# A change to a kernel

A Trainium2 kernel in raw Bass. Each change is traced through the code before it is run; then its result is given, and at the end why.

## The inputs

From the reference program:

~~~python
kernel_name = 'mk_conv_seq_d1_conv_nchw256_r2_2ba782'
_drawn_inputs = setup_inputs
def setup_inputs(seed: int=0):
    np.random.seed(seed)
    _w = jnp.asarray
    def _rec_inputs():
        import jax
        import jax.numpy as jnp
        _gk = jax.random.key(seed)
        x = -0.0002928 + 1 * jax.random.normal(jax.random.fold_in(_gk, 1), (4, 128, 32, 32), jnp.float32)
        return x
    x = _rec_inputs()
    def _L0_conv_setup():
        import jax, jax.numpy as jnp
        import numpy as np
        GN_GROUPS = 8
        GN_EPS = 1e-05
        def _group_norm(x, w, b):
            B, C, H, W = x.shape
            g = x.reshape(B, GN_GROUPS, C // GN_GROUPS, H * W)
            mean = g.mean(axis=(2, 3), keepdims=True)
            var = g.var(axis=(2, 3), keepdims=True)
            g = (g - mean) * jax.lax.rsqrt(var + GN_EPS)
            h = g.reshape(B, C, H * W)
            return h * w[None, :, None] + b[None, :, None]
        key = jax.random.key(seed)
        ks = jax.random.split(key, 11)
        B, C, H, W = (4, 128, 32, 32)
        s = 1.0 / np.sqrt(C)
        inp = {'x': jax.random.normal(ks[0], (B, C, H, W), dtype=jnp.float32), 'gn_w': jnp.ones((C,), jnp.float32), 'gn_b': jnp.zeros((C,), jnp.float32), 'qw': jax.random.normal(ks[1], (C, C), jnp.float32) * s, 'qb': jnp.zeros((C,), jnp.float32), 'kw': jax.random.normal(ks[2], (C, C), jnp.float32) * s, 'kb': jnp.zeros((C,), jnp.float32), 'vw': jax.random.normal(ks[3], (C, C), jnp.float32) * s, 'vb': jnp.zeros((C,), jnp.float32), 'pw': jax.random.normal(ks[4], (C, C), jnp.float32) * s, 'pb': jnp.zeros((C,), jnp.float32)}
        return inp
    _L0_conv_all = _L0_conv_setup()
    _L0_conv_in = {k: v for k, v in _L0_conv_all.items() if k in ('gn_w', 'gn_b', 'qw', 'qb', 'kw', 'kb', 'vw', 'vb', 'pw', 'pb')}
    del _L0_conv_all
    return {'x': x, 'L0_conv_gn_w': _L0_conv_in['gn_w'], 'L0_conv_gn_b': _L0_conv_in['gn_b'], 'L0_conv_qw': _L0_conv_in['qw'], 'L0_conv_qb': _L0_conv_in['qb'], 'L0_conv_kw': _L0_conv_in['kw'], 'L0_conv_kb': _L0_conv_in['kb'], 'L0_conv_vw': _L0_conv_in['vw'], 'L0_conv_vb': _L0_conv_in['vb'], 'L0_conv_pw': _L0_conv_in['pw'], 'L0_conv_pb': _L0_conv_in['pb']}
def setup_inputs(seed=0):
    import zlib
    import numpy as np
    out = dict(_drawn_inputs(seed))
    spreads = {'L0_conv_gn_w': (1.0, 0.2),
     'L0_conv_gn_b': (0.0, 0.1),
     'L0_conv_qb': (0.0, 0.734),
     'L0_conv_kb': (0.0, 0.8),
     'L0_conv_vb': (0.0, 0.1),
     'L0_conv_pb': (0.0, 0.1)}
    factors = {}
    for name, (base, spread) in spreads.items():
        noise = np.random.default_rng([zlib.crc32(name.encode()), seed]).standard_normal(out[name].shape)
        drawn = base * np.exp(spread * noise) if base else spread * noise
        out[name] = jnp.asarray(drawn.astype(out[name].dtype))
    for name, factor in factors.items():
        out[name] = (out[name] * factor).astype(out[name].dtype)
    return out
~~~

## The kernel

This version passes the check below. Parts that the changes do not touch are left out, as marked.

~~~python
from contextlib import ExitStack
import concourse.bass as bass
from concourse import mybir
from concourse.alu_op_type import AluOpType as ALU
F32 = mybir.dt.float32
F32R = mybir.dt.float32r
ACT = mybir.ActivationFunctionType
P = 128
Q = 32
NQ = P // Q
GROUPS = 8
# ... lines 12 to 19 stand in the diff
    KT = N // P
    CQ = GC * Q
    HALVES = N // BANK
    PT = KT // 2
    VP = len(VSPLIT)
    VFIRST = [sum(VSPLIT[:k]) for k in range(VP)]
    SCALE = float(C) ** -0.5
# ... lines 27 to 36 stand in the diff
    assert B == 4 and C == P and HALVES == 2 and CH == 8 and KT == CH and sum(VSPLIT) == KT
    with ExitStack() as ctx:
        def sb(name, shape, dt=F32):
            return ctx.enter_context(nc.sbuf_tensor(name, shape, dt))
        def psum(name, shape):
# ... lines 42 to 47 stand in the diff
        GNW, GNB, QB, KB, VB, PB = range(6)
        ident = sb("ident", [P, P])
        group_mean = sb("group_mean", [P, P])
        deviation = sb("deviation", [P, P])
        minus_half = sb("minus_half", [P, 1])
        warm = sb("warm", [P, 1])
        wa_hi = sb("wa_hi", [P, P], F32R)
        wa_lo = sb("wa_lo", [P, P], F32R)
        wpv = sb("wpv", [P, P + 3])
        g_bias = wpv[:, P + 1:P + 2]
        row_const = wpv[:, P + 2:P + 3]
        out_bias = sb("out_bias", [P, 1])
        bn = sb("bn", [P, HALVES, 6])
        chan = sb("chan", [P, 2])
        neg_mean = sb("neg_mean", [P, 1])
        cvar = sb("cvar", [P, 1])
        gvar = sb("gvar", [P, 1])
        rstd = sb("rstd", [P, 1])
        gscale = sb("gscale", [P, 1])
        gshift = sb("gshift", [P, 1])
        h = sb("h", [P, N])
        h_hi = sb("h_hi", [P, 2, N], F32R)
        h_lo = sb("h_lo", [P, 2, N], F32R)
        g_hi = sb("g_hi", [P, N], F32R)
        g_lo = sb("g_lo", [P, N], F32R)
        v = sb("v", [P, 3, KT, P])
# ... lines 74 to 94 stand in the diff
        bn_ready, chan_ready, dmean_psum, neg_mean_ready = map(sem, ("bn_ready", "chan_ready", "dmean_psum", "neg_mean_ready"))
        cvar_ready, gvar_psum, gvar_ready, rstd_ready = map(sem, ("cvar_ready", "gvar_psum", "gvar_ready", "rstd_ready"))
        gscale_ready, gshift_ready = map(sem, ("gscale_ready", "gshift_ready"))
        h0_ready = [sem(f"h0_ready{f}") for f in range(HALVES)]
        h_ready, h_hi_ready, h0_lo_ready, h_lo_ready = map(sem, ("h_ready", "h_hi_ready", "h0_lo_ready", "h_lo_ready"))
# ... lines 100 to 181 stand in the diff
                if b == 0:
                    pe.wait_ge(h0_lo_ready, f + 1)
                else:
                    pe.wait_ge(h_lo_ready, b)
                pe.matmul(to, wa_hi[:, :], h_lo[:, b % 2, cs], start=False, stop=True).then_inc(g_psum, 1)
            def value_tiles(b, k):
                if b == 0 and k == 0:
# ... lines 189 to 196 stand in the diff
                        pe.wait_ge(h0_ready[1], 1)
                    pe.wait_ge(v_ready, VP * b + k)
                    pe.wait_ge(row_ready, VP * b + k)
                for u in range(VSPLIT[k]):
                    t = VFIRST[k] + u
                    last = pe.matmul(A1[:, PW1 * u:PW1 * (u + 1)], h[:, P * t:P * (t + 1)], wpv[:, 0:PW1], start=True, stop=True)
                last.then_inc(v_psum, 1)
            def scores(c):
                b, i = c // CH, c % CH
                if c == 0:
# ... lines 207 to 209 left out
                    pe.wait_ge(h_hi_ready, HALVES)
                    pe.wait_ge(h0_lo_ready, HALVES)
                elif i == 0 or c == 1 or i == GC:
                    half = 2 if i == GC else 1
                    pe.wait_ge(g_hi_ready, HALVES * b + half)
                    pe.wait_ge(g_lo_ready, HALVES * b + half)
                if c > 1:
                    pe.wait_ge(rowmin_ready, c - 1)
                qs = slice(P * i, P * (i + 1))
                for f in range(HALVES):
                    ks = slice(BANK * f, BANK * (f + 1))
                    pe.matmul(S[:, c % 2, ks], g_hi[:, qs], h_hi[:, b % 2, ks], start=True, stop=False)
                    pe.matmul(S[:, c % 2, ks], g_hi[:, qs], h_lo[:, b % 2, ks], start=False, stop=False)
                for f in range(HALVES):
# ... lines 224 to 277 stand in the diff
                b, i = c // CH, c % CH
                scores(c)
                if i == 0:
                    value_tiles(b, 1)
                    if b < L:
                        group_deviations(b + 1)
                if i == 1:
                    project_g(b, 1)
                    if b < L:
# ... lines 287 to 306 stand in the diff
                act.wait_ge(gshift_ready, b + 1)
                if b > 1:
                    act.wait_ge(scores_psum, CH * (b - 1))
                cs = slice(BANK * f0, BANK * f1)
                act.activation(h_hi[:, b % 2, cs], x_sb[:, b, cs], ACT.Identity, bias=gshift[:, :], scale=gscale[:, :])\
                   .then_inc(h_hi_ready, f1 - f0)
            def normalize(b):
                act.wait_ge(v_psum, VP * b)
                act.activation(h[:, :], x_sb[:, b, :], ACT.Identity, bias=gshift[:, :], scale=gscale[:, :]).then_inc(h_ready, 1)
            def round_g(b, f):
                act.wait_ge(g_psum, HALVES * b + f + 1)
                if b > 0:
                    act.wait_ge(scores_psum, CH * (b - 1) + GC * (f + 1))
                if b == 0 and f == 0:
# ... lines 321 to 328 stand in the diff
                act.activation(g_hi[:, 0:P], ACC[:, 0, 0:P], ACT.Identity, bias=g_bias).then_inc(g0_hi_first, 1)
            def copy_v(b, k):
                act.wait_ge(v_psum, VP * b + k + 1)
                if b > 2:
                    act.wait_ge(part_done, CH * (b - 2))
                n = VSPLIT[k]
# ... lines 335 to 359 stand in the diff
            for c in range(STEPS):
                b, i = c // CH, c % CH
                if i == 0:
                    copy_v(b, 1)
                if i == 1:
                    round_g(b, 1)
                if i == 2:
                    copy_v(b, 2)
                if i == 3 and b < L:
# ... lines 369 to 382 stand in the diff
                if b == 0:
                    dve.wait_ge(x0_loaded[f], 16)
                else:
                    dve.wait_ge(x1_loaded if b == 1 else xs_loaded, 16)
                    dve.wait_ge(chan_ready, b)
                dve.bn_stats(bn[:, f, :], x_sb[:, b, BANK * f:BANK * (f + 1)]).then_inc(bn_ready, 1)
            def channel_stats(b):
                dve.wait_ge(bn_ready, HALVES * (b + 1))
                if b > 0:
                    dve.wait_ge(dmean_psum, b)
                    dve.wait_ge(cvar_ready, b)
                    dve.wait_ge(neg_mean_ready, b)
                dve.bn_aggr(chan[:, :], bn[:, :, :].rearrange("p a b -> p (a b)")).then_inc(chan_ready, 1)
            def channel_vars(b):
# ... lines 397 to 400 left out
                dve.scalar_tensor_tensor(cvar[:, :], A0[:, 0:1], A0[:, 0:1], chan[:, 1:2], ALU.mult, ALU.add).then_inc(cvar_ready, 1)
                dve.tensor_tensor(neg_mean[:, :], A0[:, 0:1], chan[:, 0:1], ALU.subtract).then_inc(neg_mean_ready, 1)
            def group_var(b):
# ... lines 404 to 406 left out
                dve.tensor_scalar(gvar[:, :], A0[:, 2:3], EPS, None, ALU.add).then_inc(gvar_ready, 1)
            def shift(b):
                dve.wait_ge(gscale_ready, b + 1)
                dve.wait_ge(neg_mean_ready, b + 1)
                if b > 1:
                    dve.wait_ge(h_ready, b - 1)
                    dve.wait_ge(h_hi_ready, HALVES * b)
                if b == 1:
                    dve.wait_ge(h0_ready[1], 1)
                    dve.wait_ge(h_hi_ready, HALVES)
                dve.scalar_tensor_tensor(gshift[:, :], neg_mean[:, :], gscale[:, :], cols[:, GNB:GNB + 1], ALU.mult, ALU.add)\
                   .then_inc(gshift_ready, 1)
            def split_h0(f):
                dve.wait_ge(h0_ready[f], 1)
                dve.wait_ge(h_hi_ready, f + 1)
                cs = slice(BANK * f, BANK * (f + 1))
                dve.tensor_tensor(h_lo[:, 0, cs], h[:, cs], h_hi[:, 0, cs].bitcast(F32), ALU.subtract).then_inc(h0_lo_ready, 1)
            def split_g(b, f):
                dve.wait_ge(g_hi_ready, HALVES * b + f + 1)
                cs = slice(BANK * f, BANK * (f + 1))
                if b == 0 and f == 0:
# ... lines 428 to 435 stand in the diff
                dve.scalar_tensor_tensor(g_lo[:, 0:P], ACC[:, 0, 0:P], g_bias, g_hi[:, 0:P].bitcast(F32), ALU.add, ALU.subtract)\
                   .then_inc(g0_lo_first, 1)
            def row_terms(b, k):
                n, t0 = VSPLIT[k], VFIRST[k]
                tiles = A1[:, 0:PW1 * n].rearrange("p (t c) -> p t c", t=n)
                dve.wait_ge(v_ready, VP * b + k + 1)
                if b > 1:
                    dve.wait_ge(rowmin_ready, CH * (b - 1))
                dve.tensor_scalar(row_term[:, b % 2, t0:t0 + n], tiles[:, :, P], row_const, None, ALU.add).then_inc(row_ready, 1)
            def drain_scores(c):
                b, i = c // CH, c % CH
                dve.wait_ge(scores_psum, c + 1)
# ... lines 448 to 483 stand in the diff
            channel_stats(0)
            channel_vars(0)
            group_var(0)
            half_stats(1, 0)
            dve.wait_ge(wa_hi_ready, 1)
            dve.scalar_tensor_tensor(wa_lo[:, :], product_a, -SCALE, wa_hi[:, :].bitcast(F32), ALU.mult, ALU.subtract)\
               .then_inc(wa_lo_ready, 1)
            dve.wait_ge(cols_loaded, 16)
            shift(0)
            cs0 = slice(0, BANK)
            dve.wait_ge(gshift_ready, 1)
            dve.tensor_scalar(h[:, cs0], x_sb[:, 0, cs0], gscale[:, :], gshift[:, :], ALU.mult, ALU.add).then_inc(h0_ready[0], 1)
            split_h0(0)
# ... lines 497 to 506 stand in the diff
                    channel_vars(b + 1)
                if i == 2 and b < L:
# ... lines 509 to 521 stand in the diff
                    split_g(b, 1)
                if i == 2:
                    row_terms(b, 2)
                if i == 6 and b < L:
                    split_g(b + 1, 0)
                if i == 7 and b < L:
                    row_terms(b + 1, 0)
                if i == 7 and b < L - 1:
# ... lines 530 to 542 stand in the diff
                pool.wait_ge(gvar_ready, b + 1)
                if b == 1:
                    pool.wait_ge(h0_ready[0], 1)
                    pool.wait_ge(h_hi_ready, HALVES)
                if b > 1:
                    pool.wait_ge(h_ready, b - 1)
                    pool.wait_ge(h_hi_ready, HALVES * b)
                pool.tensor_tensor(rstd[:, :], gvar[:, :], minus_half[:, :], ALU.pow).then_inc(rstd_ready, 1)
                pool.wait_ge(rstd_ready, b + 1)
                pool.tensor_tensor(gscale[:, :], rstd[:, :], cols[:, GNW:GNW + 1], ALU.mult).then_inc(gscale_ready, 1)
            def split_h(b):
                pool.wait_ge(h_ready, b)
                pool.wait_ge(h_hi_ready, HALVES * (b + 1))
# ... lines 556 to 565 stand in the diff
                               pattern=[[-1, P]], channel_multiplier=1).then_inc(ident_ready, 1)
            gm = group_mean[:, :].rearrange("p (g c) -> p g c", g=GROUPS)
            pool.memset(group_mean[:, :], 1.0 / CPG).then_inc(gm_ready, 1)
            pool.wait_ge(gm_ready, 1)
            pool.affine_select(out=gm, in_=gm, compare_op=ALU.is_ge, fill=0.0, base=0,
# ... lines 571 to 576 left out
            pool.tensor_tensor(deviation[:, :], ident[:, :], group_mean[:, :], ALU.subtract).then_inc(dev_ready, 1)
            pool.wait_ge(half_ready, 1)
            pool.wait_ge(cols_loaded, 16)
            group_scale(0)
            pool.wait_ge(gshift_ready, 1)
            pool.tensor_scalar(h[:, BANK:N], x_sb[:, 0, BANK:N], gscale[:, :], gshift[:, :], ALU.mult, ALU.add)\
                .then_inc(h0_ready[1], 1)
            for c in range(STEPS):
# ... lines 585 to 595 stand in the diff
    import concourse.bacc as bacc
    from concourse.bass_utils import run_bass_kernel_spmd
    B, C, H, W = x.shape
    given = {
        "x": np.asarray(x).reshape(B, C, H * W),
        "vectors": np.stack([L0_conv_gn_w, L0_conv_gn_b, L0_conv_qb, L0_conv_kb, L0_conv_vb, L0_conv_pb], axis=1),
        "weights": np.stack([L0_conv_qw, L0_conv_kw, np.transpose(L0_conv_pw), L0_conv_vw]),
# ... lines 603 to 605 left out
    ins = {n: nc.dram_tensor(n, a.shape, mybir.dt.from_np(a.dtype), kind="ExternalInput").ap()
           for n, a in arrays.items()}
    out = nc.dram_tensor("out", arrays["x"].shape, F32, kind="ExternalOutput").ap()
    build(nc, **ins, out=out)
    got = run_bass_kernel_spmd(nc, [arrays], core_ids=[0])
    return got.results[0]["out"].reshape(B, C, H, W)
~~~

## The check

Each version is built for the chip and then run in the instruction-level simulator with its race detector on. The run must end, and the outputs must be finite and agree with the reference within bounds. A version can fail by a data race, a semaphore race, a deadlock, NaN or inf, wrong values, a read of memory that it has not written, or a refusal by the build. The simulator fills memory that was never written with NaN and refuses most reads of bytes that still belong to an earlier tile.

## Change 1, to the kernel above

~~~diff
--- before.py
+++ after.py
@@ -12,8 +12,10 @@
 EPS = 1e-5
 BANK = 512
 GC = 4
+VSPLIT = (3, 3, 2)
+SETS = (2, 2, 4, 4, 4, 4, 4, 4, 2, 2)
+FIRST_UNIT_STEPS = (3, 5, 7, 9)
 LAG = 7
-VSPLIT = (3, 3, 2)
 def build(nc, x, vectors, weights, out):
     B, C, N = x.shape
     CH = N // P
@@ -27,10 +29,11 @@
     CPG = C // GROUPS
     STEPS = B * CH
     L = B - 1
-    NG = STEPS // GC
-    MOVED_GROUPS = NG - 1
-    DIRECT = GC * MOVED_GROUPS
-    UNITS = GC * MOVED_GROUPS
+    NS = len(SETS)
+    LS = NS - 1
+    FIRST = [sum(SETS[:k]) for k in range(NS)]
+    DIRECT = FIRST[LS]
+    SPREAD_BY_DMA = NS - 2
     UW = 2 * CQ
     PN = 2 * P
     PW1 = P + 1
@@ -42,6 +45,22 @@
             return ctx.enter_context(nc.psum_tensor(name, shape, F32))
         def sem(name):
             return ctx.enter_context(nc.semaphore(name))
+        def set_of(c):
+            n = max(k for k in range(NS) if FIRST[k] <= c)
+            return n, c - FIRST[n]
+        def is_direct(c):
+            return c < SETS[0] or c >= DIRECT
+        def direct_number(c):
+            return c if c < SETS[0] else c - DIRECT + SETS[0]
+        def columns(n):
+            b, i = FIRST[n] // CH, FIRST[n] % CH
+            return b, slice(P * i, P * (i + SETS[n]))
+        def divided_in(c):
+            for n in range(1, NS):
+                last = FIRST[n] - 1
+                if c == (FIRST_UNIT_STEPS[last] + (2 if n == 1 else 1) if last < GC else last + LAG + 1):
+                    return n - 1
+            return None
         w_in = sb("w_in", [P, 4, P])
         QW, KW, PW, VW = range(4)
         cols = sb("cols", [P, 6])
@@ -74,21 +93,25 @@
         row_term = sb("row_term", [P, 2, CH])
         s_sb = sb("s_sb", [P, 3, N])
         rowmin = sb("rowmin", [P, CH])
-        den = sb("den", [P, CH])
-        rden = sb("rden", [P, CH])
-        pT = sb("pT", [P, 2, NQ, KT, CQ])
-        blocks = [sb("blocks0", [P, NQ, KT, GC, Q]), sb("blocks1", [P, NQ, KT, GC, Q])]
+        den = sb("den", [P, 2, GC])
+        rden = sb("rden", [P, 2, GC])
+        rden_rows = sb("rden_rows", [GC, 2, P])
+        rden_bc = sb("rden_bc", [P, 2, BANK])
+        xb = sb("xb", [P, B, N])
+        pT = sb("pT", [P, 2, GC * N])
+        blocks = sb("blocks", [P, 2, GC * N])
         x_sb = sb("x_sb", [P, B, N])
-        pair_T = sb("pair_T", [P, 2, KT, 2, P])
+        pair_T = sb("pair_T", [P, KT, 2, P])
+        row_store = nc.dram_tensor("row_store", [SPREAD_BY_DMA, BANK], F32, kind="Internal").ap()
         S = psum("S", [P, 2, N])
         ACC = psum("ACC", [P, 2, BANK])
         A0 = psum("A0", [P, BANK])
         A1 = psum("A1", [P, BANK])
-        pair_out = [ACC[:, 1, 0:PN], S[:, 1, 0:PN]]
+        sums = [A0[:, 0:PN]] + [ACC[:, n % 2, 0:P * SETS[n]] for n in range(1, LS)] + [S[:, 1, 0:PN]]
         PROD_V, PROD_ROW, PROD_G, PROD_C, PROD_B = 0, P, P + 1, P + 2, P + 3
         product_a = S[:, 0, 0:P]
         x0_loaded = [sem(f"x0_loaded{f}") for f in range(HALVES)]
-        x1_loaded, xs_loaded, w_loaded, cols_loaded = map(sem, ("x1_loaded", "xs_loaded", "w_loaded", "cols_loaded"))
+        x1_loaded, xs_loaded, w_loaded, w_vp_loaded, cols_loaded = map(sem, ("x1_loaded", "xs_loaded", "w_loaded", "w_vp_loaded", "cols_loaded"))
         ident_ready, gm_ready, dev_ready, half_ready = map(sem, ("ident_ready", "gm_ready", "dev_ready", "half_ready"))
         prod_psum, wa_hi_ready, wa_lo_ready = map(sem, ("prod_psum", "wa_hi_ready", "wa_lo_ready"))
         wpv_ready, bias_ready = map(sem, ("wpv_ready", "bias_ready"))
@@ -100,82 +123,108 @@
         g0_hi_first, g0_lo_first = map(sem, ("g0_hi_first", "g0_lo_first"))
         g_psum, g_hi_ready, g_lo_ready = map(sem, ("g_psum", "g_hi_ready", "g_lo_ready"))
         v_psum, v_ready, row_ready = map(sem, ("v_psum", "v_ready", "row_ready"))
+        xb_ready = sem("xb_ready")
         scores_psum, rowmin_ready, probs_ready, blocks_ready = map(sem, ("scores_psum", "rowmin_ready", "probs_ready", "blocks_ready"))
         moved = [[sem(f"moved{k}_{a}") for a in range(NQ)] for k in range(2)]
         MOVED = 16 * NQ
         part_done = sem("part_done")
-        rden_ready, normed_ready = map(sem, ("rden_ready", "normed_ready"))
-        out_ready, stored = map(sem, ("out_ready", "stored"))
-        tp_psum, pair_done = map(sem, ("tp_psum", "pair_done"))
+        rden_ready, rows_psum, rows_ready, rows_stored, rows_spread = map(sem, ("rden_ready", "rows_psum", "rows_ready", "rows_stored", "rows_spread"))
+        bc_psum, bc_ready = map(sem, ("bc_psum", "bc_ready"))
+        normed_ready, out_ready, tail_out_ready, stored = map(sem, ("normed_ready", "out_ready", "tail_out_ready", "stored"))
+        tp_psum = sem("tp_psum")
         pair_ready = [sem(f"pair_ready{f}") for f in range(HALVES)]
-        pair_out_ready = sem("pair_out_ready")
+        def moved_view(n):
+            return pT[:, n % 2, 0:SETS[n] * N].rearrange("p (a t n) -> p a t n", a=NQ, t=KT)
+        def blocks_view(n):
+            return blocks[:, n % 2, 0:SETS[n] * N].rearrange("p (j t c q) -> p j t c q", j=NQ, t=KT, c=SETS[n])
         block = ctx.enter_context(nc.Block())
         @block.sync
         def _(sp):
-            def move_group(g):
-                sp.wait_ge(blocks_ready, GC * (g + 1))
-                if g > 1:
-                    sp.wait_ge(part_done, GC * (g - 1))
+            def move_set(n):
+                sp.wait_ge(blocks_ready, FIRST[n + 1] - SETS[0])
+                if n > 2:
+                    sp.wait_ge(part_done, FIRST[n - 1])
                 for a in range(NQ):
                     for j in range(NQ):
-                        sp.dma_start(pT[Q * j:Q * (j + 1), g % 2, a].rearrange("p t n -> p (t n)"),
-                                     blocks[g % 2][Q * a:Q * (a + 1), j].rearrange("p t c q -> p (t c q)"))\
-                          .then_inc(moved[g % 2][a], 16)
-            def store_group(g):
-                sp.wait_ge(out_ready, g + 1)
-                b, f = g // 2, g % 2
-                sp.dma_start(out[b, :, BANK * f:BANK * (f + 1)], x_sb[:, b, BANK * f:BANK * (f + 1)]).then_inc(stored, 16)
+                        sp.dma_start(moved_view(n)[Q * j:Q * (j + 1), a].rearrange("p t n -> p (t n)"),
+                                     blocks_view(n)[Q * a:Q * (a + 1), j].rearrange("p t c q -> p (t c q)"))\
+                          .then_inc(moved[n % 2][a], 16)
+            def spread_rows(n):
+                sp.wait_ge(rows_ready, n + 1)
+                sp.dma_start(row_store[n, 0:P * SETS[n]].rearrange("(c q) -> c q", q=P), rden_rows[0:SETS[n], n % 2, :])\
+                  .then_inc(rows_stored, 16)
+                sp.wait_ge(rows_stored, 16 * (n + 1))
+                if n > 1:
+                    sp.wait_ge(out_ready, n - 1)
+                sp.dma_start(rden_bc[:, n % 2, 0:P * SETS[n]], row_store[n:n + 1, 0:P * SETS[n]].to_broadcast([P, P * SETS[n]]))\
+                  .then_inc(rows_spread, 16)
+            def store_set(n):
+                if n < SPREAD_BY_DMA:
+                    sp.wait_ge(out_ready, n + 1)
+                else:
+                    sp.wait_ge(tail_out_ready, n - SPREAD_BY_DMA + 1)
+                b, cs = columns(n)
+                sp.dma_start(out[b, :, cs], xb[:, b, cs]).then_inc(stored, 16)
             for f in range(HALVES):
                 cs = slice(BANK * f, BANK * (f + 1))
                 sp.dma_start(x_sb[:, 0, cs], x[0, :, cs]).then_inc(x0_loaded[f], 16)
+            sp.wait_ge(x0_loaded[0], 16)
             sp.dma_start(x_sb[:, 1, :], x[1]).then_inc(x1_loaded, 16)
             sp.dma_start(x_sb[:, 2:B, :], x[2:B].rearrange("b c n -> c b n")).then_inc(xs_loaded, 16)
-            for g in range(MOVED_GROUPS):
-                move_group(g)
-                if g > 2:
-                    store_group(g - 3)
-            for g in range(MOVED_GROUPS - 3, MOVED_GROUPS - 1):
-                store_group(g)
-            for r in range(2):
-                sp.wait_ge(pair_out_ready, r + 1)
-                cs = slice(BANK + PN * r, BANK + PN * (r + 1))
-                sp.dma_start(out[L, :, cs], x_sb[:, L, cs]).then_inc(stored, 16)
-                if r == 0:
-                    store_group(MOVED_GROUPS - 1)
-            sp.wait_ge(stored, 16 * (MOVED_GROUPS + 2))
+            spread_rows(0)
+            move_set(1)
+            spread_rows(1)
+            store_set(0)
+            for n in range(2, LS - 1):
+                move_set(n)
+                if n > 2:
+                    store_set(n - 2)
+                spread_rows(n)
+            move_set(LS - 1)
+            for n in range(LS - 3, NS):
+                store_set(n)
+            sp.wait_ge(stored, 16 * NS)
         @block.tensor
         def _(pe):
             def group_deviations(b):
                 pe.wait_ge(chan_ready, b + 1)
                 if b > 0:
                     pe.wait_ge(gvar_ready, b)
+                if b == 2:
+                    pe.wait_ge(normed_ready, 1)
                 pe.matmul(A0[:, 0:1], deviation[:, :], chan[:, 0:1], start=True, stop=True).then_inc(dmean_psum, 1)
             def group_vars(b):
                 pe.wait_ge(cvar_ready, b + 1)
                 pe.wait_ge(neg_mean_ready, b + 1)
                 pe.matmul(A0[:, 2:3], group_mean[:, :], cvar[:, :], start=True, stop=True).then_inc(gvar_psum, 1)
-            def query_key_products():
+            def query_key_product():
                 pe.wait_ge(w_loaded, 16)
+                pe.matmul(product_a, w_in[:, QW, :], w_in[:, KW, :], start=True, stop=True).then_inc(prod_psum, 1)
+            def value_products():
                 pe.wait_ge(cols_loaded, 16)
-                pe.matmul(product_a, w_in[:, QW, :], w_in[:, KW, :], start=True, stop=True).then_inc(prod_psum, 1)
+                pe.wait_ge(w_vp_loaded, 16)
                 pe.matmul(A1[:, PROD_G:PROD_G + 1], w_in[:, KW, :], cols[:, QB:QB + 1], start=True, stop=True)
+                keep_warm(1)
                 pe.matmul(A1[:, PROD_ROW:PROD_ROW + 1], w_in[:, QW, :], cols[:, KB:KB + 1], start=True, stop=True)
+                keep_warm(1)
                 pe.matmul(A1[:, PROD_C:PROD_C + 1], cols[:, QB:QB + 1].to_broadcast([P, P]), cols[:, KB:KB + 1], start=True, stop=True)
-            def value_products():
-                pe.matmul(A1[:, PROD_V:PROD_V + P], w_in[:, VW, :], w_in[:, PW, :], start=True, stop=True)
-                pe.matmul(A1[:, PROD_B:PROD_B + 1], w_in[:, PW, :], cols[:, VB:VB + 1], start=True, stop=True).then_inc(prod_psum, 1)
+                keep_warm(1)
+                pe.matmul(A1[:, PROD_B:PROD_B + 1], w_in[:, PW, :], cols[:, VB:VB + 1], start=True, stop=True)
+                pe.matmul(A1[:, PROD_V:PROD_V + P], w_in[:, VW, :], w_in[:, PW, :], start=True, stop=True).then_inc(prod_psum, 1)
             def keep_warm(n):
                 for _ in range(n):
                     pe.matmul(S[:, 0, BANK:BANK + P], ident[:, :], ident[:, :], start=True, stop=True)
             def project_g(b, f):
-                to = ACC[:, f, :] if b == 0 else A1[:, :]
+                to = ACC[:, 0, :] if b == 0 and f == 0 else A1[:, :]
                 cs = slice(BANK * f, BANK * (f + 1))
-                if b == 0:
+                if b == 0 and f == 0:
                     pe.wait_ge(wa_hi_ready, 1)
                     pe.wait_ge(wa_lo_ready, 1)
                 else:
                     pe.wait_ge(v_ready, VP * b if f == 0 else VP * b + 2)
                     pe.wait_ge(row_ready, VP * b if f == 0 else VP * b + 2)
+                    if f == 0:
+                        pe.wait_ge(rows_ready, 2 * b)
                 pe.wait_ge(h_hi_ready, HALVES * b + f + 1)
                 pe.matmul(to, wa_hi[:, :], h_hi[:, b % 2, cs], start=True, stop=False)
                 pe.matmul(to, wa_lo[:, :], h_hi[:, b % 2, cs], start=False, stop=False)
@@ -189,8 +238,9 @@
                     pe.wait_ge(wpv_ready, 2)
                     pe.wait_ge(bias_ready, 1)
                     pe.wait_ge(h0_ready[0], 1)
-                elif k == 0 or k == 2 and b > 0:
-                    pe.wait_ge(h_ready, b)
+                elif k == 0 or k == 2:
+                    if b > 0:
+                        pe.wait_ge(h_ready, b)
                     pe.wait_ge(g_lo_ready, HALVES * b + 1 + k // 2)
                 else:
                     if b == 0 and k == 1:
@@ -224,54 +274,82 @@
                     ks = slice(BANK * f, BANK * (f + 1))
                     last = pe.matmul(S[:, c % 2, ks], g_lo[:, qs], h_hi[:, b % 2, ks], start=False, stop=True)
                 last.then_inc(scores_psum, 1)
-            def value_part(m):
-                g, u = m // GC, m % GC
-                b, pair, half = g // 2, u // 2, u % 2
+            def turn_rden(n):
+                b = FIRST[n + 1] // CH if n > 1 else 0
+                pe.wait_ge(rden_ready, n + 1)
+                pe.wait_ge(v_ready, VP * (b + 1))
+                pe.wait_ge(row_ready, VP * (b + 1))
+                if n > 0:
+                    pe.wait_ge(rows_ready, n)
+                pe.transpose(A1[0:SETS[n], 0:P], rden[:, n % 2, 0:SETS[n]], ident[:, :]).then_inc(rows_psum, 1)
+            def broadcast_rden(n):
+                pe.wait_ge(rden_ready, n + 1)
+                pe.wait_ge(rowmin_ready, STEPS - 1)
+                for c in range(SETS[n]):
+                    last = pe.transpose(S[:, 0, BANK * (n % 2) + P * c:BANK * (n % 2) + P * (c + 1)],
+                                        rden[:, n % 2, c:c + 1].to_broadcast([P, P]), ident[:, :])
+                last.then_inc(bc_psum, 1)
+            def direct_unit(n, half):
+                if half == 0:
+                    for f in range(HALVES):
+                        pe.wait_ge(pair_ready[f], 2 if n == 0 else 4)
+                    pe.wait_ge(v_ready, VP if n == 0 else VP * B)
+                    if n == 0:
+                        pe.wait_ge(gvar_ready, 2)
+                for t in range(PT * half, PT * (half + 1)):
+                    last = pe.matmul(sums[n], v[:, FIRST[n] // CH % 3, t, :], pair_T[:, t].rearrange("p d q -> p (d q)"),
+                                     start=(t == 0), stop=(t == KT - 1))
+                last.then_inc(part_done, 1)
+            def moved_unit(n, u):
+                b, size = FIRST[n] // CH, SETS[n]
+                a0, width, half = (2 * (u // 2), 2, u % 2) if size == GC else (0, NQ, u)
                 if u == 0:
                     pe.wait_ge(v_ready, VP * (b + 1))
-                    if g > 1:
-                        pe.wait_ge(out_ready, g - 1)
-                    if g == 0:
+                    if n > 2:
+                        pe.wait_ge(normed_ready, n - 1)
+                    else:
+                        for f in range(HALVES):
+                            pe.wait_ge(pair_ready[f], 2)
+                if half == 0:
+                    for a in range(a0, a0 + width):
+                        pe.wait_ge(moved[n % 2][a], MOVED * ((n + 1) // 2))
+                to = sums[n].rearrange("p (a n) -> p a n", a=NQ)[:, a0:a0 + width]
+                for t in range(PT * half, PT * (half + 1)):
+                    last = pe.matmul(to, v[:, b % 3, t, :], moved_view(n)[:, a0:a0 + width, t, :], start=(t == 0), stop=(t == KT - 1))
+                last.then_inc(part_done, 1)
+            def value_unit(m):
+                n, u = set_of(m)
+                if n in (0, LS):
+                    direct_unit(n, u)
+                else:
+                    moved_unit(n, u)
+            def transpose_probs(c):
+                k = direct_number(c)
+                pe.wait_ge(probs_ready, c + 1)
+                for f in range(HALVES):
+                    to = (ACC[:, f, :] if c < SETS[0] else (A1, A0)[f])
+                    if c == 0:
                         pe.wait_ge(g_lo_ready, HALVES)
-                if half == 0:
-                    for a in (2 * pair, 2 * pair + 1):
-                        pe.wait_ge(moved[g % 2][a], MOVED * (g // 2 + 1))
-                to = ACC[:, g % 2, :].rearrange("p (c a q) -> p a c q", c=GC, a=NQ)[:, 2 * pair:2 * pair + 2]
-                for w in range(PT):
-                    t = PT * half + w
-                    last = pe.matmul(to, v[:, b % 3, t, :], pT[:, g % 2, 2 * pair:2 * pair + 2, t, :].rearrange("p a (c q) -> p a c q", c=GC), start=(t == 0), stop=(t == KT - 1))
-                last.then_inc(part_done, 1)
-            def transpose_probs(c):
-                pe.wait_ge(normed_ready, c + 1)
-                for f in range(HALVES):
-                    to = (A1, A0)[f]
-                    if c == DIRECT and f == 0:
-                        pe.wait_ge(v_ready, VP * B)
-                        pe.wait_ge(row_ready, VP * B)
-                    if c == DIRECT and f == 1:
+                    if c == DIRECT:
+                        pe.wait_ge(rows_ready, SPREAD_BY_DMA)
                         pe.wait_ge(gvar_ready, B)
-                    if c > DIRECT:
-                        pe.wait_ge(pair_ready[f], c - DIRECT)
+                        pe.wait_ge(part_done, SETS[0])
+                    if k > 0:
+                        pe.wait_ge(pair_ready[f], k)
                     for w in range(PT):
                         t = PT * f + w
                         last = pe.transpose(to[:, P * w:P * (w + 1)], s_sb[:, c % 3, P * t:P * (t + 1)], ident[:, :])
                     last.then_inc(tp_psum, 1)
-            def value_pair(r):
-                for f in range(HALVES):
-                    pe.wait_ge(pair_ready[f], 2 * (r + 1))
-                pe.wait_ge(out_ready, MOVED_GROUPS - 1)
-                to = pair_out[r]
-                for t in range(KT):
-                    last = pe.matmul(to, v[:, L % 3, t, :], pair_T[:, r, t].rearrange("p d q -> p (d q)"), start=(t == 0), stop=(t == KT - 1))
-                last.then_inc(pair_done, 1)
             pe.wait_ge(ident_ready, 2)
-            keep_warm(8)
+            keep_warm(9)
             pe.wait_ge(dev_ready, 1)
             group_deviations(0)
-            query_key_products()
+            keep_warm(1)
+            query_key_product()
+            keep_warm(1)
             group_vars(0)
             value_products()
-            keep_warm(6)
+            keep_warm(5)
             project_g(0, 0)
             value_tiles(0, 0)
             for c in range(STEPS):
@@ -287,20 +365,28 @@
                         group_vars(b + 1)
                 if i == 2:
                     value_tiles(b, 2)
+                if i == 3 and (b == 0 or c > CH):
+                    turn_rden(2 * b if b > 0 else 0)
+                if i == 5:
+                    turn_rden(2 * b + 1)
                 if i == 6 and b < L:
                     project_g(b + 1, 0)
                 if i == 7 and b < L:
                     value_tiles(b + 1, 0)
-                if c > DIRECT:
+                if c > 0 and is_direct(c - 1):
                     transpose_probs(c - 1)
-                if LAG <= c < UNITS + LAG:
-                    value_part(c - LAG)
-            value_part(STEPS - LAG)
+                if c in FIRST_UNIT_STEPS:
+                    value_unit(FIRST_UNIT_STEPS.index(c))
+                if c >= LAG + GC:
+                    value_unit(c - LAG)
+            value_unit(STEPS - LAG)
             transpose_probs(STEPS - 1)
-            for m in range(STEPS - LAG + 1, UNITS):
-                value_part(m)
-            value_pair(0)
-            value_pair(1)
+            for m in range(STEPS - LAG + 1, FIRST[LS - 1]):
+                value_unit(m)
+            broadcast_rden(LS - 1)
+            broadcast_rden(LS)
+            for m in range(FIRST[LS - 1], STEPS):
+                value_unit(m)
         @block.scalar
         def _(act):
             def normalize_hi(b, f0, f1):
@@ -321,8 +407,7 @@
                     act.wait_ge(g0_lo_first, 1)
                     act.activation(g_hi[:, P:BANK], ACC[:, 0, P:BANK], ACT.Identity, bias=g_bias).then_inc(g_hi_ready, 1)
                     return
-                frm = ACC[:, f, :] if b == 0 else A1[:, :]
-                act.activation(g_hi[:, BANK * f:BANK * (f + 1)], frm, ACT.Identity, bias=g_bias).then_inc(g_hi_ready, 1)
+                act.activation(g_hi[:, BANK * f:BANK * (f + 1)], A1[:, :], ACT.Identity, bias=g_bias).then_inc(g_hi_ready, 1)
             def round_first_g():
                 act.wait_ge(g_psum, 1)
                 act.wait_ge(wpv_ready, 1)
@@ -335,25 +420,41 @@
                 act.copy(v[:, b % 3, VFIRST[k]:VFIRST[k] + n, :],
                          A1[:, 0:PW1 * n].rearrange("p (t c) -> p t c", t=n)[:, :, 0:P]).then_inc(v_ready, 1)
             def exponentials(c):
+                n, k = set_of(c)
                 act.wait_ge(rowmin_ready, c + 1)
+                if n > 1 and k == 0:
+                    act.wait_ge(rden_ready, n - 1)
                 act.activation(s_sb[:, c % 3, :], s_sb[:, c % 3, :], ACT.Exp, bias=rowmin[:, c % CH:c % CH + 1], scale=-1.0,
-                               accum_out=den[:, c % CH:c % CH + 1]).then_inc(probs_ready, 1)
+                               accum_out=den[:, n % 2, k:k + 1]).then_inc(probs_ready, 1)
+            def copy_rows(n):
+                act.wait_ge(rows_psum, n + 1)
+                if n > 1:
+                    act.wait_ge(rows_stored, 16 * (n - 1))
+                act.copy(rden_rows[0:SETS[n], n % 2, :], A1[0:SETS[n], 0:P]).then_inc(rows_ready, 1)
+            def copy_rden(n):
+                act.wait_ge(bc_psum, n - SPREAD_BY_DMA + 1)
+                act.wait_ge(out_ready, n - 1)
+                act.copy(rden_bc[:, n % 2, 0:PN], S[:, 0, BANK * (n % 2):BANK * (n % 2) + PN]).then_inc(bc_ready, 1)
             def copy_pair(c):
-                r, d = (c - DIRECT) // 2, c % 2
-                act.wait_ge(tp_psum, HALVES * (c - DIRECT) + 1)
-                act.copy(pair_T[:, r, 0:PT, d, :], A1[:, :].rearrange("p (t q) -> p t q", t=PT)).then_inc(pair_ready[0], 1)
+                k = direct_number(c)
+                act.wait_ge(tp_psum, HALVES * k + 1)
+                if c == DIRECT:
+                    act.wait_ge(part_done, SETS[0])
+                frm = ACC[:, 0, :] if c < SETS[0] else A1[:, :]
+                act.copy(pair_T[:, 0:PT, c % 2, :], frm.rearrange("p (t q) -> p t q", t=PT)).then_inc(pair_ready[0], 1)
             act.dma_start(cols[:, :], vectors).then_inc(cols_loaded, 16)
-            act.dma_start(w_in[:, :, :], weights.rearrange("n a b -> a n b")).then_inc(w_loaded, 16)
+            act.dma_start(w_in[:, 0:2, :], weights[0:2].rearrange("n a b -> a n b")).then_inc(w_loaded, 16)
             act.wait_ge(half_ready, 1)
             act.activation(warm[:, :], minus_half[:, :], ACT.Exp)
+            act.dma_start(w_in[:, 2:4, :], weights[2:4].rearrange("n a b -> a n b")).then_inc(w_vp_loaded, 16)
             act.wait_ge(prod_psum, 1)
             act.mul(wa_hi[:, :], product_a, -SCALE).then_inc(wa_hi_ready, 1)
+            for f in range(HALVES):
+                normalize_hi(0, f, f + 1)
             act.wait_ge(prod_psum, 2)
             act.mul(wpv[:, P:P + 3], A1[:, PROD_ROW:PROD_ROW + 3], -SCALE).then_inc(wpv_ready, 1)
             act.copy(wpv[:, 0:P], A1[:, PROD_V:PROD_V + P]).then_inc(wpv_ready, 1)
             act.activation(out_bias[:, :], A1[:, PROD_B:PROD_B + 1], ACT.Identity, bias=cols[:, PB:PB + 1]).then_inc(bias_ready, 1)
-            for f in range(HALVES):
-                normalize_hi(0, f, f + 1)
             round_first_g()
             round_g(0, 0)
             copy_v(0, 0)
@@ -369,14 +470,20 @@
                     normalize_hi(b + 1, 0, HALVES)
                 if i == 4 and b < L:
                     normalize(b + 1)
+                if i == 4:
+                    copy_rows(2 * b if b > 0 else 0)
+                if i == 6:
+                    copy_rows(2 * b + 1)
                 if i == 6 and b < L:
                     round_g(b + 1, 0)
                 if i == 7 and b < L:
                     copy_v(b + 1, 0)
-                if c > DIRECT:
+                if c > 0 and is_direct(c - 1):
                     copy_pair(c - 1)
                 exponentials(c)
             copy_pair(STEPS - 1)
+            copy_rden(LS - 1)
+            copy_rden(LS)
         @block.vector
         def _(dve):
             def half_stats(b, f):
@@ -428,8 +535,7 @@
                     dve.scalar_tensor_tensor(g_lo[:, P:BANK], ACC[:, 0, P:BANK], g_bias, g_hi[:, P:BANK].bitcast(F32), ALU.add, ALU.subtract)\
                        .then_inc(g_lo_ready, 1)
                     return
-                frm = ACC[:, f, :] if b == 0 else A1[:, :]
-                dve.scalar_tensor_tensor(g_lo[:, cs], frm, g_bias, g_hi[:, cs].bitcast(F32), ALU.add, ALU.subtract)\
+                dve.scalar_tensor_tensor(g_lo[:, cs], A1[:, :], g_bias, g_hi[:, cs].bitcast(F32), ALU.add, ALU.subtract)\
                    .then_inc(g_lo_ready, 1)
             def split_first_g():
                 dve.wait_ge(g0_hi_first, 1)
@@ -448,36 +554,50 @@
                 if i in VFIRST:
                     dve.wait_ge(row_ready, VP * b + VFIRST.index(i) + 1)
                 if c > 2:
-                    if c - 3 < DIRECT:
-                        dve.wait_ge(blocks_ready, c - 2)
+                    if is_direct(c - 3):
+                        dve.wait_ge(tp_psum, HALVES * (direct_number(c - 3) + 1))
                     else:
-                        dve.wait_ge(tp_psum, HALVES * (c - 2 - DIRECT))
+                        dve.wait_ge(blocks_ready, c - 2 - SETS[0])
                 dve.tensor_scalar(s_sb[:, c % 3, :], S[:, c % 2, :], row_term[:, b % 2, i:i + 1], None, ALU.add, ALU.min,
                                   accum_out=rowmin[:, i:i + 1]).then_inc(rowmin_ready, 1)
             def transpose_blocks(c):
-                g, k = c // GC, c % GC
-                dve.wait_ge(normed_ready, c + 1)
-                if g > 1 and k == 0:
+                n, k = set_of(c)
+                dve.wait_ge(probs_ready, c + 1)
+                if n > 2 and k == 0:
                     for a in range(NQ):
-                        dve.wait_ge(moved[g % 2][a], MOVED * (g // 2))
-                dve.transpose(blocks[g % 2][:, :, :, k, :].rearrange("p j t q -> p t j q"),
+                        dve.wait_ge(moved[n % 2][a], MOVED * ((n - 1) // 2))
+                dve.transpose(blocks_view(n)[:, :, :, k, :].rearrange("p j t q -> p t j q"),
                               s_sb[:, c % 3, :].rearrange("p (t j q) -> p t j q", t=KT, j=NQ)).then_inc(blocks_ready, 1)
-            def invert_denominator(c):
-                dve.wait_ge(probs_ready, c + 1)
-                dve.reciprocal(rden[:, c % CH:c % CH + 1], den[:, c % CH:c % CH + 1]).then_inc(rden_ready, 1)
-            def finish(g):
-                b, f = g // 2, g % 2
-                dve.wait_ge(part_done, GC * (g + 1))
-                xs = x_sb[:, b, BANK * f:BANK * (f + 1)]
-                dve.scalar_tensor_tensor(xs, ACC[:, g % 2, :], out_bias[:, :], xs, ALU.add, ALU.add).then_inc(out_ready, 1)
+            def invert_denominators(n):
+                dve.wait_ge(probs_ready, FIRST[n] + SETS[n])
+                if n > 1:
+                    dve.wait_ge(rows_psum, n - 1)
+                dve.reciprocal(rden[:, n % 2, 0:SETS[n]], den[:, n % 2, 0:SETS[n]]).then_inc(rden_ready, 1)
+            def divide(n):
+                dve.wait_ge(part_done, FIRST[n] + SETS[n])
+                if n < SPREAD_BY_DMA:
+                    dve.wait_ge(rows_spread, 16 * (n + 1))
+                else:
+                    dve.wait_ge(bc_ready, n - SPREAD_BY_DMA + 1)
+                by_rden = rden_bc[:, n % 2, 0:P * SETS[n]]
+                if n in (0, LS):
+                    dve.tensor_tensor(by_rden, sums[n], by_rden, ALU.mult).then_inc(normed_ready, 1)
+                else:
+                    by_rden = by_rden.rearrange("p (c a q) -> p a c q", c=SETS[n], a=NQ)
+                    dve.tensor_tensor(by_rden, sums[n].rearrange("p (a c q) -> p a c q", a=NQ, c=SETS[n]), by_rden, ALU.mult)\
+                       .then_inc(normed_ready, 1)
+            def add_residual(n):
+                b, cs = columns(n)
+                dve.wait_ge(normed_ready, n + 1)
+                dve.wait_ge(xb_ready, b + 1)
+                dve.tensor_tensor(xb[:, b, cs], rden_bc[:, n % 2, 0:P * SETS[n]], xb[:, b, cs], ALU.add).then_inc(tail_out_ready, 1)
             def copy_pair(c):
-                r, d = (c - DIRECT) // 2, c % 2
-                dve.wait_ge(tp_psum, HALVES * (c - DIRECT) + 2)
-                dve.tensor_copy(pair_T[:, r, PT:KT, d, :], A0[:, :].rearrange("p (t q) -> p t q", t=PT)).then_inc(pair_ready[1], 1)
-            def finish_pair(r):
-                dve.wait_ge(pair_done, r + 1)
-                xs = x_sb[:, L, BANK + PN * r:BANK + PN * (r + 1)]
-                dve.scalar_tensor_tensor(xs, pair_out[r], out_bias[:, :], xs, ALU.add, ALU.add).then_inc(pair_out_ready, 1)
+                k = direct_number(c)
+                dve.wait_ge(tp_psum, HALVES * (k + 1))
+                if c == DIRECT:
+                    dve.wait_ge(part_done, SETS[0])
+                frm = ACC[:, 1, :] if c < SETS[0] else A0[:, :]
+                dve.tensor_copy(pair_T[:, PT:KT, c % 2, :], frm.rearrange("p (t q) -> p t q", t=PT)).then_inc(pair_ready[1], 1)
             dve.memset(minus_half[:, :], -0.5).then_inc(half_ready, 1)
             half_stats(0, 0)
             half_stats(0, 1)
@@ -497,10 +617,10 @@
             split_h0(1)
             dve.wait_ge(wpv_ready, 1)
             split_first_g()
+            half_stats(1, 1)
             split_g(0, 0)
+            channel_stats(1)
             row_terms(0, 0)
-            half_stats(1, 1)
-            channel_stats(1)
             for c in range(STEPS):
                 b, i = c // CH, c % CH
                 if i == 1 and b < L:
@@ -509,13 +629,13 @@
                     group_var(b + 1)
                 if i == 3 and b < L:
                     shift(b + 1)
-                if c > 0:
-                    invert_denominator(c - 1)
-                if c > LAG + GC - 1 and (c - LAG) % GC == 0:
-                    finish((c - LAG) // GC - 1)
+                if divided_in(c) is not None:
+                    divide(divided_in(c))
                 drain_scores(c)
-                if 0 < c <= DIRECT:
+                if c > 0 and not is_direct(c - 1):
                     transpose_blocks(c - 1)
+                if c in FIRST[1:]:
+                    invert_denominators(FIRST.index(c) - 1)
                 if i == 0:
                     row_terms(b, 1)
                 if i == 1:
@@ -530,13 +650,14 @@
                     half_stats(b + 2, 0)
                     half_stats(b + 2, 1)
                     channel_stats(b + 2)
-                if c > DIRECT:
+                if c > 0 and is_direct(c - 1):
                     copy_pair(c - 1)
-            invert_denominator(STEPS - 1)
+            invert_denominators(LS)
             copy_pair(STEPS - 1)
-            finish(MOVED_GROUPS - 1)
-            finish_pair(0)
-            finish_pair(1)
+            for n in range(SPREAD_BY_DMA - 1, NS):
+                divide(n)
+                if n >= SPREAD_BY_DMA:
+                    add_residual(n)
         @block.gpsimd
         def _(pool):
             def group_scale(b):
@@ -556,10 +677,17 @@
                 if b > 1:
                     pool.wait_ge(scores_psum, CH * (b - 1))
                 pool.tensor_tensor(h_lo[:, b % 2, :], h[:, :], h_hi[:, b % 2, :].bitcast(F32), ALU.subtract).then_inc(h_lo_ready, 1)
-            def normalize_probs(c):
-                pool.wait_ge(rden_ready, c + 1)
-                pool.tensor_scalar(s_sb[:, c % 3, :], s_sb[:, c % 3, :], rden[:, c % CH:c % CH + 1], 1.0, ALU.mult, ALU.mult)\
-                    .then_inc(normed_ready, 1)
+            def add_bias(b):
+                if b == 0:
+                    pool.wait_ge(bias_ready, 1)
+                else:
+                    pool.wait_ge(x1_loaded if b == 1 else xs_loaded, 16)
+                pool.tensor_scalar(xb[:, b, :], x_sb[:, b, :], 1.0, out_bias[:, :], ALU.mult, ALU.add).then_inc(xb_ready, 1)
+            def add_residual(n):
+                b, cs = columns(n)
+                pool.wait_ge(normed_ready, n + 1)
+                pool.wait_ge(xb_ready, b + 1)
+                pool.tensor_tensor(xb[:, b, cs], rden_bc[:, n % 2, 0:P * SETS[n]], xb[:, b, cs], ALU.add).then_inc(out_ready, 1)
             pool.memset(ident[:, :], 0.0).then_inc(ident_ready, 1)
             pool.wait_ge(ident_ready, 1)
             pool.affine_select(out=ident[:, :], in_=ident[:, :], compare_op=ALU.not_equal, fill=1.0, base=0,
@@ -585,11 +713,13 @@
                 b, i = c // CH, c % CH
                 if i == 2 and b < L:
                     group_scale(b + 1)
+                if c in (1, 3, 6, 7):
+                    add_bias((1, 3, 6, 7).index(c))
                 if i == 4 and b < L:
                     split_h(b + 1)
-                if c > 0:
-                    normalize_probs(c - 1)
-            normalize_probs(STEPS - 1)
+                if divided_in(c) is not None:
+                    add_residual(divided_in(c))
+            add_residual(SPREAD_BY_DMA - 1)
 def kernel(x, L0_conv_gn_w, L0_conv_gn_b, L0_conv_qw, L0_conv_qb, L0_conv_kw, L0_conv_kb,
            L0_conv_vw, L0_conv_vb, L0_conv_pw, L0_conv_pb):
     import numpy as np
~~~

### Trace

1. Hunks in order.
- Constants: `SETS`, `FIRST` = 0,2,4,8,12,16,20,24,28,30; NS=10, LS=9, DIRECT=30, SPREAD_BY_DMA=8.
- Helpers `set_of`, `is_direct` (c=0,1,30,31), `columns`, `divided_in`.
- Buffers: `den`, `rden` by set parity; new `rden_rows`, `rden_bc`, `xb`, DRAM `row_store`; flat `pT`, `blocks`; one `pair_T`; `sums` in A0, ACC, S.
- New semaphores, among them `rows_*`, `bc_*`, `xb_ready`, `tail_out_ready`.
- SP: `move_set`, `spread_rows`, `store_set`.
- PE: split products, `project_g(0,1)` into A1, `turn_rden`, `broadcast_rden`, direct and moved units.
- ACT: split weight DMA, `copy_rows`, `copy_rden`, `copy_pair`.
- DVE: `invert_denominators`, `divide`, tail `add_residual`.
- Pool: `add_bias`, `add_residual`.

2. Space. Added per partition: `xb` 16 KiB, `rden_bc` 4, `rden_rows` 1; `pair_T` falls from 16 to 8; `pT` and `blocks` stay 32 KiB each. Growth is about 13 KiB on a total near 160 KiB, clear of the limit.

3. `divided_in`: n=1 gives last=1, 5+2=7; n=2 gives last=3, 9+1=10; then last+8 = 15, 19, 23, 27, 31; n=8 gives 35, outside the loop. So `divide` 0..6 runs at c=7,10,15,19,23,27,31 and 7..9 in the tail. PE units m=0..3 run at c=3,5,7,9, m=c-7 from c=11, 25..31 after the loop, in order, so `part_done` counts m+1. `divide(2)` needs 8, unit 7 at c=14. Consistent.

4. `turn_rden` order: c=3→0, 5→1, 11→2, 13→3, 19→4, 21→5, 27→6, 29→7; `copy_rows` follows one step later on ACT with the same n. `invert_denominators(n)` sits at DVE step FIRST[n+1]: 2,4,8,12,16,20,24,28,30. Each precedes its turn. Its `v_ready` wait: n=3 gives b=12//8=1, 6; n=7 gives b=28//8=3, 12; both met by `copy_v(b,2)` at i=2. No cycle.

5. Does A1 get two users at once? `turn_rden(0)` waits `v_ready`≥3, `row_ready`≥3, so the readers of `value_tiles(0,2)` are done. `turn_rden(2b+1)` waits `rows_ready`≥n. `project_g(b+1,0)` waits `rows_ready` 2(b+1), i.e. `copy_rows(2b+1)` done; ACT issues `copy_rows` before `round_g` at i=6. `project_g(0,1)` takes the else branch: `v_ready`, `row_ready`≥2. `value_tiles(0,2)` now waits `g_lo_ready`≥2, the split of that projection. `transpose_probs(30)` waits `rows_ready`≥8. Every hand-over of A1 has a wait.

6. Prologue products in A1: ACT reads them after `prod_psum`≥2, incremented by the last matmul; the Trainium skill, "TensorE: Matmul & The Clock Gate", states matmuls end in program order. `w_in[:,QW]` is covered by the earlier `w_loaded` wait, VW/PW by `w_vp_loaded`. `normalize_hi(0,..)` moved ahead on ACT needs `gshift_ready`, behind DVE's `wa_hi_ready` wait, already issued. The last `keep_warm(5)` writes S bank 1 while `product_a` is read from bank 0.

7. A0 as `sums[0]`. `direct_unit(0,0)` at c=3 waits `gvar_ready`≥2, so `group_var(1)` has read A0; `channel_vars(1)` finished before `group_vars(1)`. Units at c=3 and c=5 accumulate with no other A0 write between. `group_deviations(2)` at c=8 waits `normed_ready`≥1 from `divide(0)` at c=7. `transpose_probs(30)` waits `gvar_ready`≥4. Ordered.

8. ACC. `transpose_probs(0)` waits `g_lo_ready`≥2; one engine increments it, so `split_g(0,0)` on ACC[0] is included. `transpose_probs(1)` waits `pair_ready[f]`≥1. `moved_unit(1)` and `(2)` wait `pair_ready`≥2; n>2 waits `normed_ready`≥n-1, `divide(n-2)`, same bank. For size 4, pair 0 (t=0..7) finishes before pair 1's `start=True`, so cleared bits harm no open group, and data stays.

9. `moved` counts: set 1 is the first on parity 1, (1+1)//2=1; set 2 first on parity 0, 3//2=1; set 3 gives 2; set 8 gives 9//2=4, the fourth even set. `transpose_blocks` waits (n-1)//2: n=3→1, n=4→1, the move of set n-2. `blocks_ready` starts at c=2, count c-1; `move_set(n)` needs FIRST[n+1]-2, the last chunk; `drain_scores` needs (c-3)-1 = c-4 = `c - 2 - SETS[0]`. `move_set(n)` waits `part_done` FIRST[n-1], all units of set n-2. For set 8 (size 2) the views hold 2048 elements and the matmul has 4×64=256 columns. The counts agree.

10. `den`/`rden` reuse. `exponentials` at k=0 waits `rden_ready` n-1. `invert_denominators(n)` waits `rows_psum` n-1; n=9 needs 8, reached at c=29. `rden` parity 0 is rewritten for set 8 after `turn_rden(6)`, and read by `broadcast_rden(8)` after `rden_ready`≥9. Safe.

11. Semaphore sharing among DMAs. `rows_stored`: SP waits 16(n+1) straight after each store, one in flight. ACT's wait 16(n-1) is passed by SP first. `rows_spread`: can spread n+1 be in flight with spread n? The Trainium skill, "DMA: Bandwidth & Descriptors", warns that a later DMA's early completions can fill the count. Spread n≥2 waits `out_ready`≥n-1, which covers spread n-2 only. The other wait is `rows_ready`≥n+1. For spread 1: `copy_rows(1)` at ACT c=6 ← `turn_rden(1)` at PE c=5 ← `invert_denominators(1)` at DVE c=4, plus `rows_stored`≥32. `divide(0)`, the first wait on `rows_spread`≥16, is at DVE c=7, after all of these. Between the two spreads SP only runs `move_set(1)` and the row store. Nothing on SP waits for spread 0's completion, so spreads 0 and 1 are unordered, and `dve.wait_ge(rows_spread, 16)` can be met by a mix of both.

12. Later pairs. Spread 2 follows `store_set(0)` (`out_ready`≥1) and `move_set(2)`; `copy_rows(2)` at ACT c=12 follows `exponentials(11)` ← `drain_scores(11)` ← `divide(1)` at DVE c=10. Closed. Spread 3: `store_set(1)`, `out_ready`≥2; `copy_rows(3)` at c=14 precedes `divide(2)` at c=15; `move_set(3)` waits `part_done`≥4 and `blocks_ready`≥10 (DVE c=12). No link to spread 2's completion: open as well. Spread 4: `store_set(2)` waits `out_ready`≥3, closed; in general `store_set(n-2)` gives `out_ready` n-1 only, so for n=4 that is set 2, not set 3; correcting: `copy_rows(4)` at c=20 follows `divide(3)` at DVE c=19 only through `exponentials(19)`, which does close it. Spreads 5 and 7 (c=22, 30) precede `divide(4)`, `divide(6)` (c=23, 31): open.

13. Remaining. `add_bias` reads `x_sb`, now never overwritten; `xb_ready` counts b+1. `rden_bc` rewrites wait `out_ready` n-1; `copy_rden(9)` needs 8 from the final Pool `add_residual(7)`. `broadcast_rden` waits `rowmin_ready`≥31; for n=9 `rden_ready`≥10 implies drain 31, so S[:,1] is free for `sums[9]`. `broadcast_rden(9)` writes bank 1 while `copy_rden(8)` reads bank 0. `pair_T` rewrites wait `part_done`≥2. Values: unnormalised sums times `rden` in (c,a,q) order, plus x and `out_bias`. DRAM broadcast source is permitted; the Trainium skill does not say whether a zero-step transpose input is.

14. Weighing. The printed lines show no deadlock, space or value fault. The one open ordering is `rows_spread`: the wait for 16 in `divide(0)` has increments from spreads 0 and 1 with no edge between them, met first near c=7. In actual timing spread 0 probably lands well before spread 1 is issued, so a pass is possible if the detector goes by timing; by ordering alone the expected report is a semaphore race, with a data race on `rden_bc` second.

Verdict before the run: it fails with a semaphore race (chance of passing: 35 in 100).

### Result

The version failed with a semaphore race.

~~~text
SemaphoreRace: SP (I-81) increments semaphore 158:rows_spread from 16 to 32 and is not ordered after DVE (I-1254)'s wait for it >= 16, which can be met by SP (I-60) (incremented it to 16) and also by this update: on hardware the wait may pass after either.
~~~

## Trying a fix

Step 11 names it: SP (I-60) is spread 0, SP (I-81) spread 1, and `divide(0)` is DVE (I-1254) waiting for `rows_spread` >= 16. A wait in `spread_rows` for the previous spread's full count supplies the missing order for every n, including the pairs left open in step 12.

~~~diff
--- before.py
+++ after.py
@@ -155,4 +155,6 @@
                   .then_inc(rows_stored, 16)
                 sp.wait_ge(rows_stored, 16 * (n + 1))
+                if n > 0:
+                    sp.wait_ge(rows_spread, 16 * n)
                 if n > 1:
                     sp.wait_ge(out_ready, n - 1)
~~~

Spread n is now issued only after all n earlier spreads have counted, so its increment follows every increment that the wait for 16 * n in `divide(n - 1)` counts. SP waits only for its own issued DMAs, so no cycle is added, and no count or buffer changes. The remaining risk is a second fault that this race hid, in the tail broadcasts, the set views or the values; the recounted hand-overs show none. Chance of passing: 83 in 100.

The patched version passed the check.

The pass confirms that one wait orders every pair of spreads; no hunk was left to test apart. The patched version was not run on a chip. The patch cures the fault. It gives up any overlap of one spread with the next, and holds what SP queues behind a spread until the one before has landed. Waiting for `out_ready` >= n there would also order it, but after `add_residual(n - 1)`; that was not run.

## Why change 1 failed

An increment that a wait for at least a count does not count, but that can also help to meet it, must be ordered after that wait, or after the increments that the wait counted. The message reports that the first order is missing, and step 11 shows that the second is missing too. Before the change there was nothing to order: Pool's `normalize_probs` scaled the rows behind `rden_ready`, with no DMA.

The Trainium skill, "DMA: Bandwidth & Descriptors", states that two DMAs in flight on one semaphore can fill the count before the first has landed. A chip could therefore read `rden_bc` stale (not run).

The trace in hindsight. Step 11 decided it, with the right cause and the right pair. The one phrase to correct in step 12 is "`store_set(2)` waits `out_ready`≥3, closed". Spread 4 must follow `divide(3)`, which through `out_ready` takes ≥ 4; the step corrected itself by way of `exponentials(19)`.

Spreads 3, 5 and 7 recount as open in the failing version (not reported by the run); the patched version orders them.

The result settles step 14's doubt: the count already stood at 16 and the checker still objected, so it goes by ordering, not timing. The patched version keeps the zero-step transpose input of step 13, so build and simulator accept it; on the chip, not run.

To carry over. When a change adds a repeated DMA with one counting semaphore, check for each wait that the next DMA incrementing it is issued only after that wait, or another wait for the same count, has passed; SP's own wait on `rows_stored` is of the second kind. A guard two trips back protects the double-buffered slot, not a semaphore shared by both slots.
